# A change to a kernel

A Trainium2 kernel in raw Bass. Each change is traced through the code before it is run; then its result is given, and at the end why.

## The inputs

From the reference program:

~~~python
kernel_name = 'mk_conv_preact_d4_conv_nchw48_r2_64373b'
~~~

The reference program's inputs, by name, type and shape:

~~~text
x: float32 [4, 48, 128, 128]
L0_conv_qkv_w: float32 [144, 48, 1, 1]
L0_conv_dw_w: float32 [144, 1, 3, 3]
L0_conv_proj_w: float32 [48, 48, 1, 1]
L0_conv_temperature: float32 [1, 1, 1]
L1_conv_down_w: float32 [48, 48, 5]
L1_conv_down_b: float32 [48]
L1_conv_right_w: float32 [48, 48, 5]
L1_conv_right_b: float32 [48]
L1_conv_left_w: float32 [48, 48, 5]
L1_conv_left_b: float32 [48]
L2_conv_down_w: float32 [48, 48, 5]
L2_conv_down_b: float32 [48]
L2_conv_right_w: float32 [48, 48, 5]
L2_conv_right_b: float32 [48]
L2_conv_left_w: float32 [48, 48, 5]
L2_conv_left_b: float32 [48]
L3_conv_W1: float32 [48, 16]
L3_conv_b1: float32 [16]
L3_conv_gamma: float32 [8]
L3_conv_beta: float32 [8]
L3_conv_dw_w: float32 [8, 1, 3, 3]
L3_conv_dw_b: float32 [8]
L3_conv_pw_w: float32 [8, 8, 1, 1]
L3_conv_pw_b: float32 [8]
L3_conv_W2: float32 [8, 48]
L3_conv_b2: float32 [48]
~~~

## The kernel

This version passes the check below. Parts that the changes do not touch are left out, as marked.

~~~python
import itertools
from contextlib import ExitStack
import concourse.bass as bass
from concourse import mybir
ALU = mybir.AluOpType
ACT = mybir.ActivationFunctionType
AX = mybir.AxisListType.X
F32 = mybir.dt.float32
ds = bass.ds
NB, C, H, W = 4, 48, 128, 128
HALF = 64
P = HALF + C
LO, HI = slice(0, C), slice(HALF, P)
K2, J2 = H // 2, W // 2
SUB = K2 * J2
IMG = 2 * SUB
COLS = NB * IMG
BN = 512
# ... lines 19 to 21 left out
IN_ROWS = 16
IN_COLS = IN_ROWS * W
LOADS = H // IN_ROWS
BLK = 8
NBLK = K2 // BLK
ZSUB = (BLK + 2) * J2
PAIRS = 4 * NBLK
QK = 2 * C
# ... lines 30 to 34 left out
GAP = 6
HELD = 2 * (K2 // 8) - GAP
TOK = 48
# ... lines 38 to 43 left out
WQ = 16
NQ = W // WQ
LN_EPS = 1e-5
TWO = 2
FOUR = 4
# ... lines 49 to 58 stand in the diff
N_BAND = G * 3 * 5
# ... lines 60 to 64 left out
        self.eng, self.sem, self.links, self.turn = eng, sem, 0, None
# ... lines 66 to 70 left out
    def link(self, ins):
        ins.then_inc(self.sem, 1)
        self.links += 1
        self.eng.wait_ge(self.sem, self.links if self.turn is None else self.turn * self.rate + self.links)
def build(nc, x, qkv_t, v_w, dw_t, dw_v, proj_t, temp, scan_w, scan_b,
          w1, b1, gamma, beta, gdw, gdw_b, gpw_t, gpw_b, w2, b2,
          ident_c, group_half_c, group_flat_c, saved, flat, out):
    with ExitStack() as ctx:
        def sb(name, shape):
            return ctx.enter_context(nc.sbuf_tensor(name, shape, F32))
        def sem(name):
            return ctx.enter_context(nc.semaphore(name))
        image = sb("image", [128, COLS])
        identp = sb("identp", [128, 130])
        group_half = sb("group_half", [P, P])
# ... lines 86 to 91 left out
        gn_var = sb("gn_var", [128, NB])
        gn_std = sb("gn_std", [128, NB])
# ... lines 94 to 100 stand in the diff
        ident = identp[:, 1:129]
        one_row = ident[0:P, ONE:ONE + 1]
        image_l = image[0:P, :].rearrange("p (g s k j b) -> p g s k j b", g=2, s=2, k=K2, b=2)
        image_n = image[0:P, :].rearrange("p (g n b) -> p g b n", g=2, b=2)
        def cut(at, dims, parts=128):
            n = 1
            for m in dims:
                n *= m
            v = work[0:parts, at:at + n]
            if len(dims) == 2:
                v = v.rearrange("p (a b) -> p a b", a=dims[0])
# ... lines 112 to 138 stand in the diff
        v_sb, proj_sb, logits, probs, probs_n, mix_t = (cut(at + i * C, [C], C) for i in range(6))
        ones = cut(at + 6 * C, [C])
        at += 7 * C
        dwv_sb, temp_sb, col = cut(at, [9], C), cut(at + 9, [1], C), cut(at + 10, [8], QK)
# ... lines 143 to 155 stand in the diff
        back = kept + [cut(at - 256 - CHUNK, [CHUNK], P)]
        swap_tmp = cut(at - 256, [2, 64, 2], P)
# ... lines 158 to 161 left out
        at = 1024 + G * GW
# ... lines 163 to 169 left out
        at = WORK - KEPT * CHUNK
# ... lines 171 to 185 left out
        bank = [ctx.enter_context(nc.psum_tensor(f"bank{i}", [128, 512], F32)) for i in range(8)]
        bank_gram, bank_small, bank_wt = bank[2], bank[3], bank[4]
        bank_out = bank[5:7]
# ... lines 189 to 191 left out
        s_gate_w = sem("s_gate_w")
# ... lines 193 to 197 left out
        s_zero = sem("s_zero")
        s_border = sem("s_border")
        s_load = [sem(f"s_load{i}") for i in range(FOUR)]
        s_split = sem("s_split")
        s_stat = sem("s_stat")
# ... lines 203 to 206 left out
        s_gn = sem("s_gn")
# ... lines 208 to 213 stand in the diff
        s_square = sem("s_square")
        s_norm_sum = sem("s_norm_sum")
        s_sm_v = sem("s_sm_v")
        s_sm_a = sem("s_sm_a")
        s_sm_t = sem("s_sm_t")
        s_outw = sem("s_outw")
        s_conv = sem("s_conv")
        s_x1 = sem("s_x1")
        s_save = sem("s_save")
        s_raw = [sem(f"s_raw{i}") for i in range(SAVES)]
        s_keep = [sem(f"s_keep{g}") for g in range(2)]
        s_scan_w = sem("s_scan_w")
        s_scan_c = sem("s_scan_c")
# ... lines 227 to 264 left out
        def own_wait(eng, semaphore, value):
            if isinstance(value, int):
                eng.wait_ge(semaphore, value)
                return
            value = eng.compute_val(value)
            eng.wait_ge(s_gap, 2)
            eng.wait_ge(semaphore, value)
# ... lines 272 to 276 left out
        def piece(buf, t):
# ... lines 278 to 281 left out
            return buf.rearrange("p (s n) -> p s n", s=2)
        def summed(t):
# ... lines 284 to 290 stand in the diff
            if t == 0:
# ... lines 292 to 296 left out
        def send_rows(queue, t, parity):
            g, n = t // NBLK, t % NBLK
            for i in range(2):
                queue.dma_start(lines[parity, 2 * g + i, :, n * BLK:(n + 1) * BLK, :],
                                rows_home(t)[(LO, HI)[parity], i, :].rearrange("p (k w) -> p k w", k=BLK))\
                    .then_inc(s_flat[g][i] if n else s_first[g], 16)
# ... lines 303 to 322 stand in the diff
                           (b2_col[LO, :], b2.rearrange("(c o) -> c o", o=1)),
# ... lines 324 to 329 left out
            for c in range(G):
                gate_consts.append((pwr_sb[c * WQ:(c + 1) * WQ, :], gpw_t[c].partition_broadcast(WQ)))
                gate_consts.append((turned_norm[c * WQ:(c + 1) * WQ, 0:1], gamma[c:c + 1].partition_broadcast(WQ)))
# ... lines 333 to 368 stand in the diff
            def bring(t):
                g, n = t // NBLK, t % NBLK
                for half, rows in enumerate((LO, HI)):
                    src = saved[0][half].rearrange("c (g s n) -> c g s n", g=2, s=2)
# ... lines 373 to 439 left out
        def _(pool):
            pool_chain = Chain(pool, s_pool)
            def ms(v, value):
                pool_chain.link(nc.gpsimd.memset(v, value))
# ... lines 444 to 446 left out
            for m in range(2):
# ... lines 448 to 474 stand in the diff
                        continue
                    pool.wait_ge(s_norm_sum, TWO + n)
# ... lines 477 to 540 left out
            for b in range(1, NB):
                pool.wait_ge(s_tok[b], 16)
                pool.wait_ge(s_gn, 7 + b // 2)
                for j in range(3):
                    xn = toks[:, b, j * CHUNK:(j + 1) * CHUNK]
                    nc.gpsimd.tensor_scalar(xn, xn, gn_scale[:, b:b + 1], tok_shift[:, b, j:j + 1],
                                            ALU.mult, ALU.add).then_inc(s_xn, 1)
        @block.scalar
# ... lines 549 to 556 stand in the diff
                act.dma_start(dst, src).then_inc(s_const, 16)
            def split(c):
                m, b, k0 = c % FOUR, c // LOADS, c % LOADS * BLK
                act.wait_ge(s_load[m], 16 * (c // FOUR + 1))
                for q, lanes, dst in ((1, C, HI), (0, HALF, slice(0, HALF))):
                    at = m // 2 * HALF
                    src = in_bufs[m % 2][at:at + lanes, :].rearrange("p (k s j q) -> p s k j q", k=BLK, s=2, j=J2)
                    last = nc.scalar.copy(image_l[dst, b // 2, :, k0:k0 + BLK, :, b % 2], src[:, :, :, :, q])
                last.then_inc(s_split, 1)
            for c in range(LOADS):
                split(c)
            def deviation(r, c0=0, c1=NB, parts=128):
# ... lines 569 to 593 stand in the diff
            def exponentials(b):
                act.wait_ge(s_sm_v, 5 * b + 3)
# ... lines 596 to 648 stand in the diff
                src = summed(t) if layer else piece(image, t).rearrange("p s (n b) -> p b s n", b=2)
                dst = piece(image, t).rearrange("p s (n b) -> p b s n", b=2)
                for i in range(2):
                    b = t // NBLK * 2 + i
# ... lines 653 to 663 stand in the diff
                    return v.rearrange("p g k j b -> p g (k j) b")
                own_wait(act, s_swap, n + 1)
                nc.scalar.copy(swap_tmp[HI], part(LO, 1)).then_inc(s_swap, 1)
                own_wait(act, s_swap, n + 2)
# ... lines 668 to 767 left out
        def _(pe):
            mm = nc.tensor.matmul
            def group_sums(r, parts, groups, c0=0, c1=NB, which=(0, 1)):
                for i in which:
                    pe.wait_ge(s_gn_v, 3 * r + 1 + i)
                    mm(bank_gn[0:parts, i * NB + c0:i * NB + c1], groups, (mean_var[:, :, 0], gn_sq[:, :])[i][0:parts, c0:c1],
                       start=True, stop=True).then_inc(s_gn_mm, 1)
# ... lines 775 to 801 stand in the diff
                def gram_pair(i):
                    pe.wait_ge(s_qk_sb, pairs + (i + 1 + TWO))
                    if i == 0:
                        gram_free()
                    for c in range(2):
                        v = qk_sb[i % 2][:, c * 2 * QK:(c + 1) * 2 * QK]
                        last = mm(bank_gram[0:QK, 0:QK], v[:, 0:QK], v[:, QK:2 * QK], start=(i == 0 and c == 0),
                                  stop=(i == PAIRS - 1 and c == 1))
                    last.then_inc(s_gram, 1)
                for i in range(PAIRS + 1):
                    if i < PAIRS:
                        conv_pair(i)
                    if i:
                        gram_pair(i - 1)
                    if i in slots:
                        slots[i]()
            def norm_sums(b):
                pe.wait_ge(s_sm_v, 5 * b + 1)
                pe.wait_ge(s_norm_sum, TWO + (b + 1) * PAIRS)
                sums = norm_sum[b % 2].rearrange("p (c t s k) -> p c t s k", c=2, t=2, s=2)
                for n, (c, s) in enumerate(itertools.product(range(2), range(2))):
                    mm(bank_small[0:C, 0:C], ones, sums[:, c, 1, s, :], start=(n == 0), stop=(n == 3))
                for n, (c, s) in enumerate(itertools.product(range(2), range(2))):
                    mm(bank_small[0:C, C:C + 1], sums[:, c, 0, s, :], ones[:, 0:1], start=(n == 0), stop=(n == 3))
                for s in range(2):
                    last = mm(bank_small[0:C, 128:128 + C], ident[0:QK, s * C:(s + 1) * C],
# ... lines 828 to 880 stand in the diff
                wt = scan_wt[:, 3 * layer + kind]
                if scan == 0 and at and at % 16 == 0:
                    pe.wait_ge(s_ready, layer * (NBLK - 1) + at // 16)
                for g in range(2):
                    pe.wait_ge(s_state[g], done + (layer * (PASSES * STEPS + 1) + 1))
                    src = line(g, along_w, at)
# ... lines 887 to 1000 left out
        def _(dve):
# ... lines 1002 to 1052 left out
            v.memset(gn_var[:, :], 1.0).then_inc(s_stat, 1)
            dve.wait_ge(s_const, 16 * N_CONST)
            link(v.tensor_scalar(live_row[:, :], one_row, -1.0, 1.0, ALU.mult, ALU.add))
# ... lines 1056 to 1069 stand in the diff
                for s in range(2):
                    at = s * SUB + c % LOADS * BN
                    b = c // LOADS
                    last = take_stats(P, b, c % LOADS * 2 + s, image_n[:, b // 2, b % 2, at:at + BN])
                last.then_inc(s_stat, 1)
            for c in range(LOADS):
                x_stats(c)
# ... lines 1077 to 1084 stand in the diff
                dve.wait_ge(s_gram, pairs + (i + 1))
                v.tensor_copy(qk_sb[i % 2], bank[i % 2][:, 0:4 * QK]).then_inc(s_qk_sb, 1)
                dve.wait_ge(s_norm_sum, pairs + (i + 1))
                dve.wait_ge(s_qk_sb, pairs + (i + 1 + TWO))
                v.tensor_tensor(square[i % 2], qk_sb[i % 2], qk_sb[i % 2], ALU.mult).then_inc(s_square, 1)
            def softmax_step(b, t):
# ... lines 1091 to 1105 left out
                elif t == 3:
                    dve.wait_ge(s_sm_a, 2 * b + 2)
                    link(v.reciprocal(col[0:C, 7:8], col[0:C, 6:7]))
                    v.tensor_scalar(probs_n, probs, col[0:C, 7:8], None, ALU.mult).then_inc(s_sm_v, 1)
                elif t == 4:
                    dve.wait_ge(s_sm_t, 3 * b + 2)
                    v.tensor_copy(mix_t, bank_small[0:C, 64:64 + C]).then_inc(s_sm_v, 1)
# ... lines 1113 to 1132 stand in the diff
                    dve.wait_ge(s_conv, b * 2 * NBLK + 2 * n + (2 * NBLK + sub + 1))
                    if staged is not None:
                        dve.wait_ge(s_stage, staged)
                    dst = image_n[:, b // 2, b % 2, ds(sub * SUB + n * BN, BN)]
                    v.tensor_tensor(dst, dst, bank_out[sub][0:P, :], ALU.add).then_inc(s_x1, 1)
                    dve.wait_ge(s_x1, b * 2 * NBLK + 2 * n + (sub + 1 + TWO))
                    last = take_stats(P, b, 2 * n + sub, dst)
# ... lines 1140 to 1175 stand in the diff
                    softmax_step(NB - 1, t)
                if n >= NBLK - 3:
# ... lines 1178 to 1185 stand in the diff
                _, at = step_at(forward, n)
                src = (at - 1) % H if ahead else at
# ... lines 1188 to 1358 left out
    half = np.concatenate([np.arange(C) // 3, np.full(HALF - C, -1), np.arange(C) // 3])
# ... lines 1360 to 1384 left out
    saved = [nc.dram_tensor(f"saved{i}", (2, C, COLS), F32).ap() for i in range(2)]
    flat = nc.dram_tensor("flat_rows", (NB, C * H * W), F32).ap()
    out = nc.dram_tensor("out_0", (NB, C, H, W), F32, kind="ExternalOutput").ap()
    build(nc, saved=saved, flat=flat, out=out, **aps)
    r = run(nc, [{f"in_{k}": t for k, t in arrays.items()}], core_ids=[0])
    return r.results[0]["out_0"]
~~~

## The check

Each version is built for the chip and then run in the instruction-level simulator with its race detector on. The run must end, and the outputs must be finite and agree with the reference within bounds. A version can fail by a data race, a semaphore race, a deadlock, NaN or inf, wrong values, a read of memory that it has not written, or a refusal by the build. The simulator fills memory that was never written with NaN and refuses most reads of bytes that still belong to an earlier tile.

## Change 1, to the kernel above

~~~diff
--- before.py
+++ after.py
@@ -49,10 +49,13 @@
 ONE = C
 X_STATS = 1 + NB * LOADS
 SLOTS = (0, 2, 5, 8, 11, 14)
-N_CONST = 10
+N_CONST = 15
+BLOCKS = 2 * NB * NBLK
+Z_BUFS = 3
+TAIL = 2 * C // 3
 SAVES = 4
 KEPT = 5
-WORK = 13904
+WORK = 13952
 SLICE = 6
 N_GATE = 7 + 4 * G
 N_SCAN_DMA = 6 * 2 + 6 * 10
@@ -94,7 +97,8 @@
         gn_scale = sb("gn_scale", [128, NB])
         gn_shift = sb("gn_shift", [128, NB])
         live_row = sb("live_row", [P, 1])
-        scan_wt = sb("scan_wt", [P, 6, 3, P])
+        scan_area = sb("scan_area", [128, IN_COLS])
+        scan_wt = scan_area[0:P, 0:18 * P].rearrange("p (t m c) -> p t m c", t=6, m=3)
         band = sb("band", [128, 3 * G, 128])
         gates = sb("gates", [128, 8 * G + 9 * G])
         work = sb("work", [128, WORK])
@@ -112,27 +116,33 @@
             elif len(dims) == 3:
                 v = v.rearrange("p (a b c) -> p a b c", a=dims[0], b=dims[1])
             return v
-        in_bufs = [band[:, :, :].rearrange("p a b -> p (a b)")[:, 0:IN_COLS], cut(WORK - IN_COLS, [IN_COLS])]
-        rows_in = [b[0:P, :] for b in in_bufs]
-        blk_z = [cut(i * 2 * ZSUB, [2 * ZSUB], P) for i in range(2)]
-        blk_n = [cut((2 + i) * 2 * ZSUB, [2 * ZSUB], P) for i in range(2)]
-        blk_2 = [r.rearrange("p (e s n) -> p e s n", e=2, s=2) for r in rows_in]
-        at = 8 * ZSUB
-        qkv_sb = cut(at, [3 * C], P)
+        in_bufs = [band[:, :, :].rearrange("p a b -> p (a b)")[:, 0:IN_COLS], scan_area[:, :]]
+        blk_z = [cut(i * 2 * ZSUB, [2 * ZSUB]) for i in range(Z_BUFS)]
+        at = Z_BUFS * 2 * ZSUB
+        blk_2 = [cut(at + i * 4 * BN, [4 * BN], 96).rearrange("p (e s n) -> p e s n", e=2, s=2) for i in range(2)]
+        at += 8 * BN
+        qkv_sb = cut(at, [3 * C])
         at += 3 * C
-        qk_w = [cut(at + i * 6 * QK, [3, 2 * QK], P) for i in range(2)]
-        qk_w_taps = [w.rearrange("p d (t s c) -> p d t s c", t=2, s=2) for w in qk_w]
-        at += 12 * QK
-        qk_w2 = cut(at, [2, QK], P)
+        qkv_2 = cut(at, [QK], 96)
+        at += QK
+        qk_w = cut(at, [3, 2 * QK])
+        qk_w_taps = qk_w.rearrange("p d (t s c) -> p d t s c", t=2, s=2)
+        at += 6 * QK
+        qk_w2 = cut(at, [2, QK], 96)
         at += 2 * QK
-        v_taps = cut(at, [9, P], C)
-        at += 9 * P
-        out_w = [cut(at + i * 3 * P, [3, P], P) for i in range(2)]
-        at += 6 * P
-        out_w2 = cut(at, [2, C], P)
+        v_taps = cut(at, [9, 128], C)
+        at += 9 * 128
+        v_taps2 = cut(at, [2, 96], C)
+        at += 2 * 96
+        out_w = cut(at, [3, QK])
+        out_w_sides = out_w.rearrange("p d (s c) -> p d s c", s=2)
+        at += 3 * QK
+        out_w2 = cut(at, [2, C], 96)
         at += 2 * C
-        dw_sb = cut(at, [9, 3 * C], P)
-        at += 27 * C
+        dw_sb = cut(at, [9, 3 * C])
+        qk_sb = [cut(at + i * 4 * QK, [4 * QK]) for i in range(2)]
+        square = [cut(at + (2 + i) * 4 * QK, [4 * QK]) for i in range(2)]
+        at += 16 * QK
         gram = cut(at, [QK], QK)
         norms_sq, norms_sb = cut(at + QK, [C + 1], C), cut(at + QK + C + 1, [C + 1], C)
         at += 2 * QK + 2
@@ -143,13 +153,9 @@
         at += 18
         zero_row = cut(at, [J2], P)
         at += J2
-        qk_sb = [cut(at + i * 4 * C * 2, [4 * C * 2]) for i in range(2)]
-        at += 16 * C
-        square = [cut(at + i * 4 * QK, [4 * QK]) for i in range(2)]
-        at += 8 * QK
         band_tail = band[:, :, :].rearrange("p a b -> p (a b)")[:, IN_COLS:]
         norm_sum = [band_tail[:, i * 4 * QK:(i + 1) * 4 * QK] for i in range(2)]
-        assert at <= WORK - IN_COLS, at
+        assert at <= WORK, at
         nat = cut(0, [CHUNK], P)
         at = WORK - KEPT * CHUNK
         kept = [cut(at + i * CHUNK, [CHUNK], P) for i in range(KEPT)]
@@ -208,6 +214,8 @@
         s_wts = sem("s_wts")
         s_stage = sem("s_stage")
         s_pack = sem("s_pack")
+        s_pack_a = sem("s_pack_a")
+        s_fill = [sem(f"s_fill{i}") for i in range(Z_BUFS)]
         s_qk = sem("s_qk")
         s_qk_sb = sem("s_qk_sb")
         s_gram = sem("s_gram")
@@ -284,7 +292,7 @@
             return piece(image if t < HELD else back[t % GAP], t).rearrange("p s (n b) -> p b s n", b=2)
         def unsaved(eng, layer, t):
             if layer == 0:
-                eng.wait_ge(*((s_save, 32) if t < NBLK else (s_raw[t % NBLK // 2], 32)))
+                eng.wait_ge(*((s_save, 16 * 2 * 8) if t < NBLK else (s_raw[t % NBLK // 2], 32)))
             elif t < HELD:
                 eng.wait_ge(s_keep[t // NBLK], 32 * (NBLK, HELD - NBLK)[t // NBLK])
         def rows_home(t):
@@ -303,20 +311,56 @@
         def hidden_views(i):
             return (hid[:, i * 512:(i + 1) * 512].rearrange("p (g t c) -> p t g c", g=4, t=4),
                     bank[2 + i][:, :].rearrange("p (t g c) -> p t g c", t=4, g=4))
-        TAPS = [(LO, 0, 0, 1), (LO, 1, 0, 0), (HI, 0, 0, 2), (HI, 1, 0, 1), (LO, 1, 1, 2), (HI, 0, 1, 0)]
+        def conv_block(b, n):
+            return n if b == 0 else NBLK + (b - 1) * 2 * NBLK + n
+        def out_block(b, n):
+            return 2 * NBLK + b * 2 * NBLK + n if b < NB - 1 else BLOCKS - NBLK + n
+        def block_used(eng, g):
+            phase, n = divmod(g - NBLK, NBLK)
+            if phase % 2 and phase > 0 or phase == 2 * NB - 2:
+                eng.wait_ge(s_conv, 2 * NBLK + phase // 2 * 2 * NBLK + 2 * (n + 1))
+            else:
+                eng.wait_ge(s_qk, 4 + (phase // 2 + 1 if phase >= 0 else 0) * PAIRS + 4 * (n + 1))
+        GAPS = [(slice(C, HALF), slice(HALF + TAIL, P), 1, 0), (slice(P, 128), slice(TAIL, C), 0, 1)]
+        def quarter(m, dy, side):
+            part = (slice(HALF, HALF + TAIL), slice(0, TAIL))[side]
+            if dy == 1:
+                rows = blk_z[m][part, :].rearrange("p (s n) -> p s n", s=2)[:, :, J2:(BLK + 1) * J2]
+            else:
+                at = (dy // 2 + 1) * J2
+                rows = blk_z[m][part, at:at + 2 * (ZSUB - J2)].rearrange("p (s n) -> p s n", s=2)[:, ::-1, 0:BLK * J2]
+            cols = (slice(0, J2 - 1), slice(1, J2))[side]
+            return rows.rearrange("p s (k j) -> p s k j", j=J2)[:, :, :, cols]
+        def packed(m, dy, side):
+            rows = blk_2[m][dy * TAIL:(dy + 1) * TAIL, side].rearrange("p s (k j) -> p s k j", j=J2)
+            return rows[:, :, :, (slice(1, J2), slice(0, J2 - 1))[side]]
+        TAIL_TAPS = [(slice(TAIL, HALF), 0, 0), (slice(HALF + TAIL, 128), 1, 2)]
+        TAPS = [(LO, 0, 1), (LO, 1, 0), (HI, 0, 2), (HI, 1, 1)]
         def conv_rows(sub):
             return [(0, 1, -1), (1, 0, 0), (2, 1, 0)] if sub == 0 else [(0, 0, 0), (1, 1, 0), (2, 0, 1)]
         @block.sync
         def _(sp):
             rows = x.rearrange("b c h w -> b c (h w)")
             sp.wait_ge(s_gap, 2)
-            with sp.Fori(0, NB) as b:
-                with sp.Fori(0, LOADS // FOUR) as q:
-                    for m in range(FOUR):
-                        sp.wait_ge(s_split, b * LOADS + q * FOUR + m + 1)
-                        src = rows[ds(b, 1), :, ds(q * FOUR * IN_COLS + m * IN_COLS, IN_COLS)]
-                        sp.dma_start(in_bufs[m % 2][(LO, HI)[m // 2], :],
-                                     src.rearrange("b c n -> (b c) n")).then_inc(s_load[m], 16)
+            def load(c):
+                m, b, k = c % FOUR, c // LOADS, c % LOADS
+                sp.wait_ge(s_split, c + 1)
+                sp.dma_start(in_bufs[m % 2][m // 2 * HALF:m // 2 * HALF + C, :],
+                             rows[b, :, k * IN_COLS:(k + 1) * IN_COLS]).then_inc(s_load[m], 16)
+            def fill(g):
+                m = g % Z_BUFS
+                sp.wait_ge(s_stage, g + 1)
+                for gap, channels, to, of in GAPS:
+                    dst, src = (blk_z[m][r, J2:J2 + 2 * (BLK + 1) * J2].rearrange("p (k j) -> p k j", j=J2)
+                                for r in (gap, channels))
+                    sp.dma_start(dst[:, :, to:to + J2 - 1], src[:, :, of:of + J2 - 1]).then_inc(s_fill[m], 16)
+            for c in range(3 * FOUR):
+                load(c)
+            for g in range(NBLK):
+                fill(g)
+                if 1 <= g < 6:
+                    for c in range(FOUR * (g + 2), FOUR * (g + 3)):
+                        load(c)
             gate_consts = [(gdw_sb, gdw.partition_broadcast(128)), (gam_sb, gamma.partition_broadcast(128)),
                            (bet_sb, beta.partition_broadcast(128)), (dwb_sb, gdw_b.partition_broadcast(128)),
                            (pwb_sb, gpw_b.partition_broadcast(128)),
@@ -333,36 +377,45 @@
                 gate_consts.append((turned_norm[c * WQ:(c + 1) * WQ, 1:2], beta[c:c + 1].partition_broadcast(WQ)))
                 gate_consts.append((w2r_sb[c * WQ:(c + 1) * WQ, :], w2[c].partition_broadcast(WQ)))
             assert len(gate_consts) == N_GATE
-            for dst, src in gate_consts:
-                sp.dma_start(dst, src).then_inc(s_gate_w, 16)
+            for g in range(NBLK, 2 * NBLK):
+                fill(g)
+                for dst, src in gate_consts[(g - NBLK) * 5:(g - NBLK + 1) * 5]:
+                    sp.dma_start(dst, src).then_inc(s_gate_w, 16)
             sp.wait_ge(s_b2_spread, 16 * 8)
             sp.dma_start(b2_tok[:, :], spread.rearrange("(p j) -> p j", j=3)).then_inc(s_b2_tok, 16)
-            sp.wait_ge(s_scan_w, 1)
-            n_dma = 0
-            for t in range(6):
+            def scan_weights(t):
                 for cols in (LO, HI):
                     sp.dma_start(scan_wt[ONE:ONE + 1, t, 1, cols], scan_b[:, t:t + 1].rearrange("c o -> o c"),
                                  allow_slow_non_contiguous=True).then_inc(s_scan_c, 16)
-                    n_dma += 1
-            for t in range(6):
-                for qi, rows in enumerate((LO, HI)):
+                for qi, part in enumerate((LO, HI)):
                     for qo, cols in enumerate((LO, HI)):
-                        shifts = [m for m in (-1, 0, 1) if 0 <= 2 * m + qi - qo + 2 < 5]
-                        for m in shifts:
-                            sp.dma_start(scan_wt[rows, t, m + 1, cols],
-                                         scan_w[t][:, 2 * m + qi - qo + 2, :]).then_inc(s_scan_c, 16)
-                            n_dma += 1
-            assert n_dma == N_SCAN_DMA
-            sp.wait_ge(s_x1, TWO + 2 * 2 * NBLK)
-            for half, rows in enumerate((LO, HI)):
-                sp.dma_start(saved[0][half, :, 0:2 * IMG], image[rows, 0:2 * IMG]).then_inc(s_save, 16)
-            for i in range(SAVES):
-                sp.wait_ge(s_x1, TWO + (NB - 1) * 2 * NBLK + (i + 1) * 2 * NBLK // SAVES)
-                for half, rows in enumerate((LO, HI)):
-                    dst, src = (v.rearrange("p (s n) -> p s n", s=2)[:, :, i * IMG // SAVES:(i + 1) * IMG // SAVES]
-                                for v in (saved[0][half, :, 2 * IMG:], image[rows, 2 * IMG:]))
-                    sp.dma_start(dst, src).then_inc(s_raw[i], 16)
-            sp.wait_ge(s_save, 32)
+                        for m in (-1, 0, 1):
+                            if 0 <= 2 * m + qi - qo + 2 < 5:
+                                sp.dma_start(scan_wt[part, t, m + 1, cols],
+                                             scan_w[t][:, 2 * m + qi - qo + 2, :]).then_inc(s_scan_c, 16)
+            for g in range(2 * NBLK, 4 * NBLK):
+                fill(g)
+                if 3 * NBLK <= g < 3 * NBLK + 6:
+                    if g == 3 * NBLK:
+                        sp.wait_ge(s_scan_w, 1)
+                    scan_weights(g - 3 * NBLK)
+            halves_in = [image[part, :].rearrange("p (g s n) -> p g s n", g=2, s=2) for part in (LO, HI)]
+            halves_out = [saved[0][half].rearrange("c (g s n) -> c g s n", g=2, s=2) for half in range(2)]
+            def keep(g, cols, signal):
+                for half in range(2):
+                    sp.dma_start(halves_out[half][:, g, :, cols], halves_in[half][:, g, :, cols]).then_inc(signal, 16)
+            for g in range(4 * NBLK, 7 * NBLK):
+                fill(g)
+                if g >= 5 * NBLK and g % 2:
+                    sp.wait_ge(s_x1, TWO + 2 * 2 * NBLK)
+                    i = (g - 5 * NBLK) // 2
+                    keep(0, slice(i * IMG // 8, (i + 1) * IMG // 8), s_save)
+            for g in range(7 * NBLK, BLOCKS):
+                fill(g)
+                for i in {4: (0,), 6: (1,), 7: (2, 3)}.get(g - 7 * NBLK, ()):
+                    sp.wait_ge(s_x1, TWO + (NB - 1) * 2 * NBLK + (i + 1) * 2 * NBLK // SAVES)
+                    keep(1, slice(i * IMG // SAVES, (i + 1) * IMG // SAVES), s_raw[i])
+            sp.wait_ge(s_save, 16 * 2 * 8)
             for i in range(SAVES):
                 sp.wait_ge(s_raw[i], 32)
             sp.wait_ge(s_back_gap, GAP)
@@ -448,27 +501,24 @@
                 nc.gpsimd.memset(in_bufs[m][32:HALF, :], 0.0)
                 nc.gpsimd.memset(in_bufs[m][96:128, :], 0.0).then_inc(s_gap, 1)
             pool.wait_ge(s_gap, 2)
+            ms(qk_w, 0.0)
+            ms(ones, 1.0)
+            nc.gpsimd.memset(out_w, 0.0).then_inc(s_zero, 1)
+            pool.wait_ge(s_zero, 1)
+            ms(zero_row, 0.0)
+            for m in range(Z_BUFS):
+                nc.gpsimd.memset(blk_z[m], 0.0).then_inc(s_border, 1)
             for m in range(2):
-                ms(blk_n[m], 0.0)
-                nc.gpsimd.memset(blk_z[m], 0.0).then_inc(s_border, 1)
-                pool.wait_ge(s_border, m + 1)
-            ms(ones, 1.0)
-            ms(zero_row, 0.0)
-            ms(qk_w[0], 0.0)
-            ms(qk_w[1], 0.0)
-            ms(qk_w2, 0.0)
-            ms(v_taps, 0.0)
-            ms(out_w[0], 0.0)
-            ms(out_w2, 0.0)
-            nc.gpsimd.memset(out_w[1], 0.0).then_inc(s_zero, 1)
-            pool.wait_ge(s_zero, 1)
-            nc.gpsimd.memset(scan_wt[:, :, :, :], 0.0).then_inc(s_scan_w, 1)
-            pool.wait_ge(s_scan_w, 1)
+                nc.gpsimd.memset(blk_2[m], 0.0).then_inc(s_border, 1)
+            pool.wait_ge(s_border, Z_BUFS + 2)
             for b in range(NB):
                 for i in range(PAIRS):
                     n = b * PAIRS + i
                     pool.wait_ge(s_square, n + 1)
                     if i == 0:
+                        if b == 1:
+                            pool.wait_ge(s_split, FOUR + NB * LOADS)
+                            nc.gpsimd.memset(scan_wt, 0.0).then_inc(s_scan_w, 1)
                         if b >= 2:
                             pool.wait_ge(s_sm_t, 3 * (b - 2) + 1)
                         nc.gpsimd.tensor_copy(norm_sum[b % 2], square[i % 2]).then_inc(s_norm_sum, 1)
@@ -549,8 +599,11 @@
         def _(act):
             consts = [(identp[:, :], ident_c), (group_half[:, :], group_half_c),
                       (qkv_sb[LO, :], qkv_t), (qkv_sb[HI, :], qkv_t),
-                      (dw_sb[LO].rearrange("p a b -> p (a b)"), dw_t.partition_broadcast(C)),
-                      (dw_sb[HI].rearrange("p a b -> p (a b)"), dw_t.partition_broadcast(C)),
+                      (qkv_sb[C:HALF, :], qkv_t[TAIL:C, :]), (qkv_sb[P:128, :], qkv_t[TAIL:C, :]),
+                      (qkv_2[0:TAIL, :], qkv_t[0:TAIL, 0:QK]), (qkv_2[TAIL:2 * TAIL, :], qkv_t[0:TAIL, 0:QK]),
+                      (qkv_2[2 * TAIL:3 * TAIL, :], qkv_t[0:TAIL, 0:QK]),
+                      (dw_sb[0:HALF].rearrange("p a b -> p (a b)"), dw_t.partition_broadcast(HALF)),
+                      (dw_sb[HALF:128].rearrange("p a b -> p (a b)"), dw_t.partition_broadcast(HALF)),
                       (v_sb, v_w), (dwv_sb, dw_v), (proj_sb, proj_t), (temp_sb, temp.partition_broadcast(C))]
             assert len(consts) == N_CONST
             for dst, src in consts:
@@ -569,25 +622,28 @@
                 act.wait_ge(s_gn_v, 3 * r + 3)
                 nc.scalar.activation(gn_std[0:parts, c0:c1], gn_var[0:parts, c0:c1], ACT.Sqrt).then_inc(s_gn_std, 1)
             deviation(0, 0, 1)
-            def stage(b, n, m):
+            def stage(g):
+                phase, n = divmod(g - NBLK, NBLK)
+                b = phase // 2 + (phase % 2 == 0) if phase < 2 * NB - 2 else NB - 1
+                b, m = max(b, 0), g % Z_BUFS
                 for sub in range(2):
                     kk0, rows = 1 - sub, BLK + 1
-                    top = isinstance(n, int) and n == 0 and sub == 1
-                    bottom = isinstance(n, int) and n == NBLK - 1 and sub == 0
+                    top, bottom = n == 0 and sub == 1, n == NBLK - 1 and sub == 0
                     if top or bottom:
                         o = sub * ZSUB + (0 if top else BLK + 1) * J2
-                        nc.scalar.copy(blk_z[m][:, o:o + J2], zero_row)
-                        nc.scalar.copy(blk_n[m][:, o:o + J2], zero_row)
+                        nc.scalar.copy(blk_z[m][0:P, o:o + J2], zero_row)
                         rows = BLK
                         kk0 += top
-                    for buf, part, d, e in ((blk_z, slice(0, P), (0, J2), (0, J2)),
-                                            (blk_n, LO, (0, J2 - 1), (1, J2)), (blk_n, HI, (1, J2), (0, J2 - 1))):
-                        dst = buf[m][part, sub * ZSUB + kk0 * J2:sub * ZSUB + (kk0 + rows) * J2]
-                        src = image_l[part, b // 2, sub, ds(n * BLK - 1 + kk0, rows), e[0]:e[1], b % 2]
-                        last = nc.scalar.activation(dst.rearrange("p (k j) -> p k j", j=J2)[:, :, d[0]:d[1]],
-                                                    src, ACT.Identity,
-                                                    bias=gn_shift[part, b:b + 1], scale=gn_scale[part, b:b + 1])
+                    dst = blk_z[m][0:P, sub * ZSUB + kk0 * J2:sub * ZSUB + (kk0 + rows) * J2]
+                    src = image_l[0:P, b // 2, sub, n * BLK - 1 + kk0:n * BLK - 1 + kk0 + rows, :, b % 2]
+                    last = nc.scalar.activation(dst.rearrange("p (k j) -> p k j", j=J2), src, ACT.Identity,
+                                                bias=gn_shift[0:P, b:b + 1], scale=gn_scale[0:P, b:b + 1])
                 last.then_inc(s_stage, 1)
+            def middle_row(g):
+                act.wait_ge(s_stage, g + 1)
+                for side in range(2):
+                    last = nc.scalar.copy(packed(g % 2, 1, side), quarter(g % Z_BUFS, 1, side))
+                last.then_inc(s_pack_a, 1)
             def norms(b):
                 act.wait_ge(s_sm_v, 5 * b + 2)
                 nc.scalar.activation(norms_sb, norms_sq, ACT.Sqrt).then_inc(s_sm_a, 1)
@@ -596,53 +652,34 @@
                 nc.scalar.activation(probs, logits, ACT.Exp, bias=col[0:C, 5:6],
                                      accum_out=col[0:C, 6:7]).then_inc(s_sm_a, 1)
             act.wait_ge(s_gn, 1)
-            act.wait_ge(s_border, 2)
-            for n in range(NBLK):
-                if n >= 2:
-                    act.wait_ge(s_qk, 4 * n)
-                stage(0, n, n % 2)
-                for c in range(4 * n, min(4 * n + 4, (NB - 1) * LOADS)):
-                    split(LOADS + c)
-            deviation(1, 1, NB)
-            act.wait_ge(s_gn, 2)
-            def attention(b, last=False):
-                for n in range(2):
-                    own_wait(act, s_conv, b * 2 * NBLK + (2 * NBLK - 2 + 2 * n))
-                    own_wait(act, s_qk, b * PAIRS + (PAIRS + 4 * n))
-                    stage(b + 1, n, n)
-                norms(b)
-                own_wait(act, s_qk, b * PAIRS + (PAIRS + 8))
-                stage(b + 1, 2, 0)
-                exponentials(b)
-                own_wait(act, s_qk, b * PAIRS + (PAIRS + 12))
-                stage(b + 1, 3, 1)
-                with act.Fori(2, NBLK // 2 - 1) as h:
-                    for u in range(2):
-                        own_wait(act, s_qk, b * PAIRS + 8 * h + (PAIRS + 4 * u))
-                        stage(b + 1, 2 * h + u, u)
-                for n in range(NBLK - 2, NBLK):
-                    own_wait(act, s_qk, b * PAIRS + (PAIRS + 4 * n))
-                    stage(b + 1, n, n % 2)
-                for n in range(2):
-                    own_wait(act, s_qk, b * PAIRS + (2 * PAIRS + 4 * n))
-                    stage(b, n, n)
-                if last:
-                    for n in range(2, NBLK):
-                        own_wait(act, s_conv, b * 2 * NBLK + (2 * NBLK + 2 * n - 2))
-                        stage(b, n, n % 2)
-                        if n in (3, 5):
-                            (norms if n == 3 else exponentials)(b + 1)
-                    return
-                with act.Fori(1, NBLK // 2 - 1) as h:
-                    for u in range(2):
-                        own_wait(act, s_conv, b * 2 * NBLK + 4 * h + (2 * NBLK + 2 * u - 2))
-                        stage(b, 2 * h + u, u)
-                for n in range(NBLK - 2, NBLK):
-                    own_wait(act, s_conv, b * 2 * NBLK + (2 * NBLK + 2 * n - 2))
-                    stage(b, n, n % 2)
-            for b in range(NB - 2):
-                attention(b)
-            attention(NB - 2, True)
+            act.wait_ge(s_border, Z_BUFS + 2)
+            stage(0)
+            middle_row(0)
+            stage(1)
+            middle_row(1)
+            for c in range(LOADS, LOADS + 4):
+                split(c)
+            stage(2)
+            for c in range(LOADS + 4, LOADS + 8):
+                split(c)
+            for g in range(2, BLOCKS):
+                block_used(act, g - 2)
+                middle_row(g)
+                if g == NBLK - 1:
+                    deviation(1, 1, NB)
+                    act.wait_ge(s_gn, 2)
+                if g + 1 < BLOCKS:
+                    stage(g + 1)
+                if g < 6:
+                    for c in range(LOADS + 4 * g, LOADS + 4 * g + 4):
+                        split(c)
+                phase, n = divmod(g - NBLK, NBLK)
+                if phase in (0, 2, 4) and n in (1, 2):
+                    (norms if n == 1 else exponentials)(phase // 2)
+                if phase == 5 and n in (3, 5):
+                    (norms if n == 3 else exponentials)(NB - 1)
+                if g == BLOCKS - 1:
+                    deviation(2, 0, 2)
             def normalise(layer, t):
                 act.wait_ge(s_gn, 2 * layer + 3 + t // NBLK)
                 unsaved(act, layer, t)
@@ -653,11 +690,6 @@
                     last = nc.scalar.activation(dst[:, i], src[:, i], ACT.Identity, bias=gn_shift[0:P, b:b + 1],
                                                 scale=gn_scale[0:P, b:b + 1])
                 return last
-            for n in range(NBLK):
-                act.wait_ge(s_conv, NB * 2 * NBLK + 2 * n - 2)
-                stage(NB - 1, n, n % 2)
-                if n == 0:
-                    deviation(2, 0, 2)
             def exchange(along_w, i, n):
                 def part(rows, s):
                     v = image_l[rows, :, s, :, ds(i, 1), :] if along_w else image_l[rows, :, s, ds(i, 1), :, :]
@@ -775,27 +807,25 @@
             pe.wait_ge(s_const, 16 * N_CONST)
             group_sums(0, P, group_half[:, :], 0, 1)
             pe.wait_ge(s_wts, 1)
-            def query_keys(stages, pairs, slots, gram_free, packed):
+            def query_keys(b, slots, gram_free):
+                pairs = b * PAIRS
                 def conv_pair(i):
                     n, sub, kp = i // 4, (i // 2) % 2, 2 * (i % 2)
+                    g = conv_block(b, n)
                     if i % 4 == 0:
-                        pe.wait_ge(s_stage, stages + (n + 1))
-                        if packed is not None:
-                            pe.wait_ge(s_pack, packed + (2 * n + 2))
+                        pe.wait_ge(s_fill[g % Z_BUFS], 32 * (g // Z_BUFS + 1))
+                        pe.wait_ge(s_pack_a, g + 1)
+                        pe.wait_ge(s_pack, 2 * g + 2)
                     pe.wait_ge(s_qk_sb, pairs + (i + 1))
                     for c in range(2):
                         dst = bank[i % 2][:, c * 2 * QK:(c + 1) * 2 * QK]
-                        prods = [(buf, dy, s, dk) for buf in range(2) for dy, s, dk in conv_rows(sub)
-                                 if packed is None or buf == 0 or dy == 2]
-                        for t, (buf, dy, s, dk) in enumerate(prods):
+                        for dy, s, dk in conv_rows(sub):
                             o = s * ZSUB + (1 + 2 * (kp + c) + dk) * J2
-                            last = mm(dst, (blk_z, blk_n)[buf][n % 2][:, o:o + 2 * J2],
-                                      qk_w[buf][:, dy],
-                                      start=(t == 0), stop=(packed is None and t == len(prods) - 1))
-                        for side in range(0 if packed is None else 2):
+                            mm(dst, blk_z[g % Z_BUFS][:, o:o + 2 * J2], qk_w[:, dy], start=(dy == 0), stop=False)
+                        for side in range(2):
                             o = (kp + c) * 2 * J2
                             last = mm(dst.rearrange("p (t s c) -> p t s c", t=2, s=2)[:, :, side, :],
-                                      blk_2[n % 2][:, side, sub, o:o + 2 * J2],
+                                      blk_2[g % 2][:, side, sub, o:o + 2 * J2],
                                       qk_w2[:, side, :].rearrange("p (t c) -> p t c", t=2),
                                       start=False, stop=(side == 1))
                     last.then_inc(s_qk, 1)
@@ -828,53 +858,53 @@
                               gram[:, s * C:(s + 1) * C], start=(s == 0), stop=(s == 1))
                 last.then_inc(s_sm_t, 1)
             def mixing(b):
-                own_wait(pe, s_sm_v, 5 * b + 4)
+                pe.wait_ge(s_sm_v, 5 * b + 4)
                 mm(bank_small[0:C, 64:64 + C], probs_n, proj_sb, start=True, stop=True).then_inc(s_sm_t, 1)
             def tap_weights(b):
                 if not isinstance(b, int) or b == 0:
                     pe.wait_ge(s_wts, 2)
                 pe.wait_ge(s_sm_v, 5 * b + 5)
                 for t in range(9):
-                    last = mm(bank_wt[0:P, t * C:(t + 1) * C], v_taps[:, t, :], mix_t, start=True, stop=True)
+                    mm(bank_wt[:, t * C:(t + 1) * C], v_taps[:, t, :], mix_t, start=True, stop=True)
+                for side in range(2):
+                    last = mm(bank_small[0:96, 256 + side * C:256 + (side + 1) * C], v_taps2[:, side, :], mix_t,
+                              start=True, stop=True)
                 last.then_inc(s_sm_t, 1)
-            def output_conv(b, stages, packed, behind={}):
+            def output_conv(b, behind={}):
                 pe.wait_ge(s_outw, b + 1)
                 for n in range(NBLK):
-                    pe.wait_ge(s_stage, stages + (n + 1))
-                    pe.wait_ge(s_pack, packed + (2 * n + 2))
+                    g = out_block(b, n)
+                    pe.wait_ge(s_fill[g % Z_BUFS], 32 * (g // Z_BUFS + 1))
+                    pe.wait_ge(s_pack_a, g + 1)
+                    pe.wait_ge(s_pack, 2 * g + 2)
                     for sub in range(2):
                         pe.wait_ge(s_x1, b * 2 * NBLK + (2 * n + sub + 1))
-                        prods = []
                         for dy, s, dk in conv_rows(sub):
                             o = s * ZSUB + (1 + dk) * J2
                             for side, cols in enumerate((LO, HI)):
-                                prods.append((cols, out_w[0][:, dy, cols], blk_z[n % 2][:, o:o + BLK * J2]))
+                                mm(bank_out[sub][cols, :], out_w_sides[:, dy, side, :],
+                                   blk_z[g % Z_BUFS][:, o:o + BLK * J2], start=(dy == 0), stop=False)
                         for side, cols in enumerate((LO, HI)):
-                            prods.append((cols, out_w2[:, side, :], blk_2[n % 2][:, side, sub, :]))
-                        for side, cols in enumerate((LO, HI)):
-                            prods.append((cols, out_w[1][:, 2, cols], blk_n[n % 2][:, o:o + BLK * J2]))
-                        for t, (cols, weights, data) in enumerate(prods):
-                            last = mm(bank_out[sub][cols, :], weights, data, start=(t < 2), stop=(t >= len(prods) - 2))
+                            last = mm(bank_out[sub][cols, :], out_w2[:, side, :], blk_2[g % 2][:, side, sub, :],
+                                      start=False, stop=True)
                         last.then_inc(s_conv, 1)
                         if (n, sub) in behind:
                             behind[n, sub]()
-            query_keys(0, 0, {PAIRS - 2: lambda: group_sums(1, P, group_half[:, :], 1, NB)}, lambda: None, None)
+            query_keys(0, {PAIRS - 2: lambda: group_sums(1, P, group_half[:, :], 1, NB)}, lambda: None)
             def next_query_keys(b):
-                query_keys(b * 2 * NBLK + NBLK, b * PAIRS + PAIRS,
-                           {SLOTS[1] - 1: lambda: norm_sums(b), SLOTS[4] - 1: lambda: mixing(b),
-                            SLOTS[5] - 1: lambda: tap_weights(b)},
-                           lambda: pe.wait_ge(s_sm_v, 5 * b + 1),
-                           b * 4 * NBLK)
+                query_keys(b + 1, {SLOTS[1] - 1: lambda: norm_sums(b), SLOTS[4] - 1: lambda: mixing(b),
+                                   SLOTS[5] - 1: lambda: tap_weights(b)},
+                           lambda: pe.wait_ge(s_sm_v, 5 * b + 1))
             for b in range(NB - 2):
                 next_query_keys(b)
-                output_conv(b, b * 2 * NBLK + 2 * NBLK, b * 4 * NBLK + 2 * NBLK)
+                output_conv(b)
             next_query_keys(NB - 2)
-            output_conv(NB - 2, (2 * NB - 2) * NBLK, (NB - 2) * 4 * NBLK + 2 * NBLK,
+            output_conv(NB - 2,
                         {(1, 0): lambda: norm_sums(NB - 1), (5, 0): lambda: mixing(NB - 1),
                          (6, 0): lambda: tap_weights(NB - 1),
                          (6, 1): lambda: group_sums(2, P, group_half[:, :], 0, 2, (0,)),
                          (7, 1): lambda: group_sums(2, P, group_half[:, :], 0, 2, (1,))})
-            output_conv(NB - 1, (2 * NB - 1) * NBLK, (NB - 1) * 4 * NBLK)
+            output_conv(NB - 1)
             def step(layer, done, scan, n):
                 forward, along_w, kind, _ = SCANS[scan]
                 at, _ = step_at(forward, n)
@@ -1056,14 +1086,19 @@
             v.tensor_copy(group_tok[:, :].rearrange("p (g n) -> p g n", n=8),
                           group_half[:, 0:C].rearrange("p (g n) -> p g n", n=3)[:, :, 0:1].to_broadcast([P, 16, 8]))
             dve.wait_ge(s_zero, 1)
-            for rows, pos, buf, dx in TAPS:
+            for taps in (TAIL_TAPS, TAPS):
+                for part, side, dx in taps:
+                    for dy in range(3):
+                        last = v.tensor_tensor(qk_w_taps[part, dy, :, side, :],
+                                               qkv_sb[part, 0:QK].rearrange("p (t c) -> p t c", t=2),
+                                               dw_sb[part, dy * 3 + dx, 0:QK].rearrange("p (t c) -> p t c", t=2),
+                                               ALU.mult)
+                link(last)
+            for side in range(2):
                 for dy in range(3):
-                    v.tensor_tensor(qk_w_taps[buf][rows, dy, :, pos, :],
-                                    qkv_sb[rows, 0:QK].rearrange("p (t c) -> p t c", t=2),
-                                    dw_sb[rows, dy * 3 + dx, 0:QK].rearrange("p (t c) -> p t c", t=2), ALU.mult)
-            for side, dx in ((0, 0), (1, 2)):
-                for dy, rows in enumerate((LO, HI)):
-                    last = v.tensor_tensor(qk_w2[rows, side, :], qkv_sb[rows, 0:QK], dw_sb[rows, dy * 3 + dx, 0:QK], ALU.mult)
+                    part = slice(dy * TAIL, (dy + 1) * TAIL)
+                    last = v.tensor_tensor(qk_w2[part, side, :], qkv_2[part, :], dw_sb[part, dy * 3 + 2 * side, 0:QK],
+                                           ALU.mult)
             last.then_inc(s_wts, 1)
             def x_stats(c):
                 dve.wait_ge(s_split, c + 1 + FOUR)
@@ -1077,8 +1112,14 @@
             dve.wait_ge(s_stat, 1 + LOADS)
             group_norm(0, P, NSTAT, 0, 1)
             for t in range(9):
-                for cols in (LO, HI):
-                    last = v.tensor_scalar(v_taps[:, t, cols], v_sb, dwv_sb[:, t:t + 1], None, ALU.mult)
+                for cols, channels in ((LO, LO), (slice(C, HALF), slice(TAIL, C)), (HI, LO),
+                                       (slice(P, 128), slice(TAIL, C))):
+                    v.tensor_scalar(v_taps[:, t, cols], v_sb[:, channels], dwv_sb[:, t:t + 1], None, ALU.mult)
+            for side in range(2):
+                for dy in range(3):
+                    t = dy * 3 + 2 * side
+                    last = v.tensor_scalar(v_taps2[:, side, dy * TAIL:(dy + 1) * TAIL], v_sb[:, 0:TAIL],
+                                           dwv_sb[:, t:t + 1], None, ALU.mult)
             last.then_inc(s_wts, 1)
             def take_pair(pairs, i):
                 dve.wait_ge(s_qk, pairs + (i + 1 + 4))
@@ -1113,20 +1154,18 @@
                 else:
                     dve.wait_ge(s_sm_t, 3 * b + 3)
                     taps = bank_wt[:, 0:9 * C].rearrange("p (y x c) -> p y x c", y=3, x=3)
-                    for rows, pos, buf, dx in TAPS:
-                        v.tensor_copy(out_w[buf][rows, :, (LO, HI)[pos]], taps[rows, :, dx, :])
-                    for side, dx in ((0, 0), (1, 2)):
-                        for dy, rows in enumerate((LO, HI)):
-                            last = v.tensor_copy(out_w2[rows, side, :], taps[rows, dy, dx, :])
-                    last.then_inc(s_outw, 1)
-            def pack(stages, n, sides=(0, 1)):
-                dve.wait_ge(s_stage, stages + (n + 1))
+                    for part, side, dx in TAIL_TAPS:
+                        last = v.tensor_copy(out_w_sides[part, :, side, :], taps[part, :, dx, :])
+                    link(last)
+                    for part, side, dx in TAPS:
+                        v.tensor_copy(out_w_sides[part, :, side, :], taps[part, :, dx, :])
+                    v.tensor_copy(out_w2, bank_small[0:96, 256:256 + 2 * C].rearrange("p (s c) -> p s c", s=2))\
+                        .then_inc(s_outw, 1)
+            def pack(g, sides=(0, 1)):
+                dve.wait_ge(s_stage, g + 1)
                 for side in sides:
-                    src = (HI, LO)[side]
-                    rows = blk_n[n % 2][src, :].rearrange("p (s n) -> p s n", s=2)
-                    v.tensor_copy(blk_2[n % 2][HI, side], rows[:, :, J2:(BLK + 1) * J2])
-                    v.tensor_copy(blk_2[n % 2][LO, side, 0], rows[:, 1, 0:BLK * J2])
-                    last = v.tensor_copy(blk_2[n % 2][LO, side, 1], rows[:, 0, J2:(BLK + 1) * J2])
+                    for dy in (0, 2):
+                        last = v.tensor_copy(packed(g % 2, dy, side), quarter(g % Z_BUFS, dy, side))
                     last.then_inc(s_pack, 1)
             def add_block(b, n, staged, between=None):
                 for sub in range(2):
@@ -1140,36 +1179,39 @@
                     if between and sub == 0:
                         between()
                 return last
+            pack(0)
             for i in range(PAIRS):
                 take_pair(0, i)
                 if 1 <= i <= (NB - 1) * LOADS:
                     x_stats(LOADS + i - 1)
+                if i % 4 in (1, 2) and i // 4 < NBLK - 1:
+                    pack(i // 4 + 1, (i % 4 - 1,))
                 if i == PAIRS - 3:
                     dve.wait_ge(s_stat, X_STATS)
                     group_norm(1, P, NSTAT, 1, NB)
-            pack(NBLK, 0)
+            pack(conv_block(1, 0))
             def take_all(b):
                 for i in range(PAIRS):
                     take_pair(b * PAIRS + PAIRS, i)
                     if i % 4 in (1, 2) and i // 4 < NBLK - 1:
-                        pack(b * 2 * NBLK + NBLK, i // 4 + 1, (i % 4 - 1,))
+                        pack(conv_block(b + 1, i // 4 + 1), (i % 4 - 1,))
                     if i == PAIRS - 3:
-                        pack(b * 2 * NBLK + 2 * NBLK, 0)
+                        pack(out_block(b, 0))
                     if i in SLOTS:
                         softmax_step(b, SLOTS.index(i))
             for b in range(NB - 2):
                 take_all(b)
                 for n in range(NBLK - 1):
-                    pack(b * 2 * NBLK + 2 * NBLK, n + 1)
-                    add_block(b, n, b * 2 * NBLK + n + (2 * NBLK + 2))
-                add_block(b, NBLK - 1, None, lambda: pack(b * 2 * NBLK + 3 * NBLK, 0)).then_inc(s_stat, 1)
+                    pack(out_block(b, n + 1))
+                    add_block(b, n, out_block(b, n + 1) + 1)
+                add_block(b, NBLK - 1, None, lambda: pack(conv_block(b + 2, 0))).then_inc(s_stat, 1)
             take_all(NB - 2)
             dve.wait_ge(s_stat, X_STATS + 2)
             for n in range(NBLK):
                 if n < NBLK - 1:
-                    pack((2 * NB - 2) * NBLK, n + 1)
-                last = add_block(NB - 2, n, (2 * NB - 2) * NBLK + n + 2 if n < NBLK - 1 else None,
-                                 (lambda: pack((2 * NB - 1) * NBLK, 0)) if n == NBLK - 1 else None)
+                    pack(out_block(NB - 2, n + 1))
+                last = add_block(NB - 2, n, out_block(NB - 2, n + 1) + 1 if n < NBLK - 1 else None,
+                                 (lambda: pack(out_block(NB - 1, 0))) if n == NBLK - 1 else None)
                 if n == NBLK - 1:
                     last.then_inc(s_stat, 1)
                 for t in {0: (0,), 1: (1,), 3: (2,), 4: (3,), 5: (4,), 7: (5,)}.get(n, ()):
@@ -1178,8 +1220,8 @@
                     group_norm(2, P, NSTAT, 0, 2, (n - NBLK + 3,))
             for n in range(NBLK):
                 if n < NBLK - 1:
-                    pack((2 * NB - 1) * NBLK, n + 1)
-                last = add_block(NB - 1, n, (2 * NB - 1) * NBLK + n + 2 if n < NBLK - 1 else None)
+                    pack(out_block(NB - 1, n + 1))
+                last = add_block(NB - 1, n, out_block(NB - 1, n + 1) + 1 if n < NBLK - 1 else None)
             last.then_inc(s_stat, 1)
             def step(layer, done, scan, n):
                 forward, along_w, kind, ahead = SCANS[scan]
~~~

### Trace

1. Hunks in order.
- Constants: N_CONST 15, BLOCKS = 64, Z_BUFS 3, TAIL 32, WORK 13952.
- `scan_area` [128, 2048] holds `scan_wt` and also serves as `in_bufs[1]`.
- `work` layout: three `blk_z`, two 96-partition `blk_2`, no `blk_n`; `dw_sb` shares columns with `qk_sb`/`square`.
- New `s_pack_a`, `s_fill[3]`; `unsaved` threshold 256.
- SP: unrolled loads, `fill`, gate constants, scan weights and saves spread over fills.
- Pool: fewer memsets, `scan_wt` zeroed at b == 1.
- ACT: more constants, `stage(g)`, `middle_row(g)`, one loop over g, `deviation(2, 0, 2)` at its last trip.
- PE: new operands and waits; `v_taps2` results in `bank_small` 256:352.
- DVE: tail taps, `v_taps2`, new `pack`.

2. Space. `work`: 3840 + 4096 + 144 + 96 + 576 + 192 + 1152 + 192 + 288 + 96 + 1536 + 194 + 336 + 18 + 64 = 12820, within 13952. The tile growth is 192 B for `work` and 128 B for `scan_area`, on tiles partly left out, so the whole total cannot be formed. N_CONST: 2 + 4 + 3 + 2 + 4 = 15. The gate slices cover 40 entries, and G = 8 gives 39. Scan DMAs: 6 × 12 = 72.

3. Block numbers. Conv of image 0 is 0..7, image 1 is 8..15, output 0 is 16..23, conv 2 is 24..31, output 1 is 32..39, conv 3 is 40..47, output 2 is 48..55, output 3 is 56..63. `stage` gives b = 0, 1, 0, 2, 1, 3, 2, 3. `block_used` on block 3 waits s_qk ≥ 4 + 16. On block 53 (phase 5, n 5) it waits s_conv ≥ 16 + 32 + 12. Both match the baselines in `take_pair` and `add_block`.

4. Does `stage` overwrite a block in use? `stage(g + 1)` writes slot (g + 1) % 3, last block g - 2, behind `block_used(act, g - 2)`. PE took that block only after its fill and packs, so those reads are over too.

5. Does `pack(g)` race with PE reading `blk_2[g % 2]`? Its s_stage wait reaches only g - 3. In `take_all`, however, block k + 1 is packed after pair 4k + 1 was taken, so block k - 1 is finished. In the output phases `add_block` of n - 1 came first. At the boundaries, pair 29 or 31, or block 7 sub 0, plays that part. The order exists in DVE's position.

6. Are the shifted views right? For dy 0, `quarter` starts at 64, splits 576 each and reverses: sub 0 reads 640, sub 1 reads 64. For dy 2: 704 and 128. `conv_rows` gives exactly those offsets. Row 48:64 holds channels 32:48 shifted right (side 0, dx 0); 112:128 holds them shifted left (side 1, dx 2). The tail tap over 32:48 is overwritten by TAPS after `link(last)`. Edge columns of `blk_2` and of 112:128 keep the pool's zeros. Partitions 48:64 receive 0 × scale + shift from `stage`; the lines forming the shift there are left out. Whether the builder's slicing takes `::-1` is not printed either.

7. Fills. The two DMAs of block g add 32 to `s_fill[g % 3]`, and the next user of that slot comes after PE. PE waits 32 × (g // 3 + 1), a full count; the Trainium skill's DMA page says only the full increment means that the data has landed.

8. Loads against splits. `load(11)` needs s_split 12, splits 0..7. ACT then splits 8..11; SP's g = 1 loads 12..15 after fill 1. ACT at g = 2 splits 16..19, loaded after fill 2. The last, 28..31, goes at g = 5. Pool zeroes `scan_wt` after s_split 36, and SP writes it only after s_scan_w 1. No crossing.

9. `dw_sb` under `qk_sb`: DVE reads it before the s_wts increment; PE waits for that, and the first `qk_sb` write waits on PE's pair. Each weight operand starts at partition 0, 32, 64 or 96, and all outputs without memset (`v_taps`, `v_taps2`, `qk_w2`, `out_w2`) are covered in full. `bank_small` 256:352 is read before DVE increments s_outw, and DVE's step 0 of the next image follows it.

10. Softmax on ACT. Phase 0: norms(0) follows stage(10) and exponentials(0) follows stage(11); DVE needs them at pairs 5 and 8, and at pair 8 block 10 already has its middle row. Phase 5: norms(3) at n 3 follows stage of n 4, and exponentials at n 5 follows stage of n 6. DVE's steps at n 3 and n 4 can be served.

11. Saves: odd g from 41 to 55 give 8 × 2 × 16 = 256 on s_save. The image-1 adds end before DVE takes conv 3's pairs, so the wait at g = 41 clears. The s_x1 waits before the s_raw saves at 60, 62 and 63 ask for adds through n 1, 3 and then 5 and 7, with the necessary fills already issued.

12. `deviation(2, 0, 2)` has moved. Before, it ran in the last loop at `if n == 0:`, after block 56's stage. That stage waited s_conv ≥ 62, work PE could finish with no later DVE step. Now it runs `if g == BLOCKS - 1`, g = 63, behind `block_used(act, 61)`: phase 6, n 5, s_conv ≥ 16 + 48 + 12 = 76.

13. Who needs its result? DVE runs `group_norm(2, P, NSTAT, 0, 2, (n - NBLK + 3,))` at n = 5, 6, 7 of image 2: parts 0, 1, 2. PE's two sums stand at (6, 1) and (7, 1). ACT's Sqrt waits s_gn_v ≥ 9 and raises s_gn_std. The body of `group_norm` is left out. No other printed call completes round 2, and the final DVE loop has only packs and adds. On the printed structure part 2 forms the variance, takes the standard deviation and makes scale and shift.

14. Run it. DVE after add 7 of image 2 has packed block 56, raises s_gn_v to 9 and awaits s_gn_std. ACT passes g = 56 and g = 57 on blocks 54 and 55. At g = 58 it needs block 56 in full: s_conv ≥ 66. PE can do block 56, whose pack exists. At g = 59 ACT needs block 57, s_conv ≥ 68. PE waits s_pack ≥ 2 × 57 + 2 = 116, and `pack(57)` stands behind part 2 on DVE. ACT never reaches g = 63, so DVE's standard deviation never comes. The cycle is DVE → ACT → PE → DVE, on every schedule.

15. Forecast. The first failure expected is this deadlock, certain if part 2 waits for the Sqrt; the old placement at n == 0, before ACT needed any later pack, fits that. Weaker doubts are the shift in partition 48 and the reversed slice, both resting on unprinted lines. The three-slot rotation, fills and packs hold.

Verdict before the run: it deadlocks (chance of passing: 30 in 100).

### Result

The version deadlocked.

~~~text
DeadlockException: Deadlock detected!
simulate(): machine quiescent with 9 timeline(s) still parked — deadlock:
  Core 0: ACT waits for PE, PE waits for DVE, DVE waits for ACT.
  The program has branches, so an instruction said to be still to come may never run.
  Core 0: ACT is stuck at I-1969 (EventSemaphore, just before kernel.py:645): s_conv (Sem136) is 66 and must be >= 68. PE I-5217 (Matmult, kernel.py:888) would add 1, but comes 8 instructions after I-5209, where PE is stuck; 13 more instructions would add to it.
  Core 0: PE is stuck at I-5209 (EventSemaphore, just before kernel.py:885): s_pack (Sem122) is 114 and must be >= 116. DVE I-16081 (TensorCopy, kernel.py:1168) would add 1, but comes 6 instructions after I-16071, where DVE is stuck; 13 more instructions would add to it.
  Core 0: DVE is stuck at I-16071 (Reciprocal, kernel.py:1060): s_gn_std (Sem118) is 2 and must be >= 3. ACT I-1998 (Activation, kernel.py:623) would add 1, but comes 25 instructions after I-1969, where ACT is stuck; 5 more instructions would add to it.
  Core 0: SP is stuck at I-445 (DMACopy, kernel.py:356): s_stage (Sem121) is 60 and must be >= 61. ACT I-1973 (Activation, kernel.py:639) would add 1, but comes 4 instructions after I-1969, where ACT is stuck; 3 more instructions would add to it.
  Core 0: PL is stuck at I-1110 (EventSemaphore, just before kernel.p
~~~

## Trying a fix

Steps 12 to 14 found this: ACT parks at s_conv 66 of 68, PE at s_pack 114 of 116, DVE at s_gn_std 2 of 3. A repair that moves the call must issue `deviation(2, 0, 2)` after `stage(56)` and before g = 59; g = 56 serves, with block 57 already staged.

~~~diff
--- before.py
+++ after.py
@@ -679,5 +679,5 @@
                 if phase == 5 and n in (3, 5):
                     (norms if n == 3 else exponentials)(NB - 1)
-                if g == BLOCKS - 1:
+                if g == BLOCKS - NBLK:
                     deviation(2, 0, 2)
             def normalise(layer, t):
~~~

At g = 56 ACT has issued everything that PE's block 55 and DVE's `pack(56)` need, so s_gn_v can reach 9 and the Sqrt frees DVE before any wait on block 57. The remaining fills and saves look orderly, and gn_std columns 0:2 are apart from image 3's scale. Left-out waits over the reused columns of `work`, after the convolution, and the values of partitions 48:64 are the remaining risk, since the deadlock came before any comparison. Chance of passing: 80 in 100.

The patched version passed the check.

The run confirms the move: the ring is gone, and the later fills, saves and the comparison pass too; the patched version was not run on a chip. The patch cures the fault and keeps the merged loop. It gives up one overlap: `middle_row(57)` now stands behind the Sqrt, and so behind image 2's last add, where in change 1 only block 55's use held it. The check finds no other fault.

## Why change 1 failed

The deciding rule comes from the code: an engine cannot pass its own unmet wait, so a result must be issued before any wait on work that its consumer does only after receiving it.

Before the change the call stood under `if n == 0:`, behind s_conv ≥ 62, and so ahead of every wait on image 3's output blocks. A chip would hang too (not run); the Trainium skill's page on debugging hangs lists unsatisfiable semaphore waits as a cause.

The trace in hindsight. The forecast was right. Steps 12 to 14 hold and decided it: the moved call and the ring of three waits, with both block thresholds foreseen.

Step 13 rested on the left-out body of `group_norm`; the Reciprocal stuck on s_gn_std bears it out. The doubts of step 6, the shift in partitions 48 to 63 and the reversed slice, stand unchanged in the patched version, which passed, so the check accepts both; that run settles nothing about a chip.

To carry over. When separate engine loops are merged into one and a small producer instruction moves to a later trip, list the waits now in front of it and check that none needs work that its consumer's engine issues only after receiving the result.
